# A change to a kernel

A Trainium2 kernel in raw Bass. Each change is traced through the code before it is run; then its result is given, and at the end why.

## The inputs

From the reference program:

~~~python
kernel_name = 'mk_macaron_d1_jaxref_r8_9af496'
~~~

The reference program's inputs, by name, type and shape:

~~~text
L0_attn_x: float32 [16, 256, 128]
L0_attn_W_in: float32 [256, 128]
L0_attn_conv_w: float32 [128, 1, 5]
L0_attn_conv_b: float32 [128]
L0_attn_a_param: float32 [128]
L0_attn_W_out: float32 [128, 128]
L0_attn_ln_w: float32 [128]
L0_attn_ln_b: float32 [128]
L0_ffn_router_weight: float32 [32, 128]
L0_ffn_router_bias: float32 [32]
L0_ffn_gate_w: float32 [32, 64, 128]
L0_ffn_up_w: float32 [32, 64, 128]
L0_ffn_down_w: float32 [32, 128, 64]
L0_ffn_shared_gate_w: float32 [128, 128]
L0_ffn_shared_up_w: float32 [128, 128]
L0_ffn_shared_down_w: float32 [128, 128]
~~~

## The kernel

This version passes the check below. Parts that the changes do not touch are left out, as marked.

~~~python
from contextlib import ExitStack
import concourse.bass as bass
from concourse import mybir
F32 = mybir.dt.float32
F32R = mybir.dt.float32r
I32 = mybir.dt.int32
ALU = mybir.AluOpType
ACT = mybir.ActivationFunctionType
AX = mybir.AxisListType
P = 128
SEQS, SEQ = 16, 256
BLK = 512
NBLK = SEQS * SEQ // BLK
TT = BLK // P
SB = BLK // SEQ
E, I = 32, 64
NPAIR = E * I // P
NT = NPAIR + 1
NG, PG = 4, E // 4
GTOP, TOP = 2, 4
SCALE = 2.5
# ... lines 22 to 24 left out
FAR, GONE = -2.0e38, -3.0e38
LAG = 3
# ... lines 27 to 39 stand in the diff
        self.engine, self.sem, self.base, self.n = engine, sem, base, 0
    def done(self, instruction):
        instruction.then_inc(self.sem, 1)
        self.n += 1
    def wait(self):
        self.engine.wait_ge(self.sem, self.base + self.n)
def macaron_kernel(nc, x, W_in, conv_w, conv_b, a_param, W_out, ln_w, ln_b, router_w, router_b,
# ... lines 47 to 49 left out
    with ExitStack() as ctx:
        def sb(name, shape, dt=F32):
            return ctx.enter_context(nc.sbuf_tensor(name, shape, dt))
        def psum(name):
# ... lines 54 to 72 stand in the diff
        beat_at = sb("beat_at", [P, NG, NG])
        bias_b = sb("bias_b", [P, E])
# ... lines 75 to 79 left out
        cbias_half = sb("cbias_half", [P, 1])
        a_raw = sb("a_raw", [P, 1])
# ... lines 82 to 88 stand in the diff
        hid_lo = [sb(f"hid_lo{n}", [P, BLK], F32R) for n in range(RING)]
        LN = (1, 2, 3, 4)
        stats = {k: sb(f"stats{k}", [P, TT, 6]) for k in LN}
        meanvar = {k: sb(f"meanvar{k}", [P, TT, 2]) for k in LN}
# ... lines 93 to 110 left out
        x2 = [sb(f"x2_{n}", [P, TT, P]) for n in range(3)]
# ... lines 112 to 116 left out
        conv = [sb("conv0", [P, SB, SEQ]), sb("conv1", [P, SB, SEQ])]
# ... lines 118 to 144 left out
        masked = sb("masked", [P, TT, E + TOP])
        top8 = sb("top8", [P, TT, 8])
        replaced = sb("replaced", [P, TT, E + TOP])
# ... lines 148 to 156 stand in the diff
        dve_const = sem("dve_const")
        a_done = sem("a_done")
# ... lines 159 to 165 stand in the diff
        weighted_done = sem("weighted_done")
        hid_done = sem("hid_done")
# ... lines 168 to 181 left out
        route = {k: sem(f"route{k}") for k in (1, 4)}
        route_transposed = {k: sem(f"route_transposed{k}") for k in (1, 4)}
        wT_done = {k: sem(f"wT_done{k}") for k in (1, 4)}
# ... lines 185 to 196 left out
        res_done = sem("res_done")
        x1_b_done = sem("x1_b_done")
        scaled_done = sem("scaled_done")
        x2_done = sem("x2_done")
# ... lines 201 to 249 stand in the diff
                return (at(NORM4, b - 1) + at(ROUTE4, b - 2) + at(OUTPUT, b - 3)
                        + (at(NEXT, b + 1) if b < NBLK - 1 else []))
            return at(CHAIN, b + 2) + at(PREPARE, b + 3)
        def due(steps, name, slot):
            return [b for step, when, b in steps if step == name and when == slot]
        def parts_due(steps, name, slot):
# ... lines 256 to 262 stand in the diff
        setup_banks = [gate_ps[0], gate_ps[1], up_ps[0], up_ps[1]]
        def setup_bank(n):
            return setup_banks[n % len(setup_banks)][:, :]
        def first_tile(k, b):
            return ORDER.index((k, b)) * NT
        def first_pair(k, b):
            return ORDER.index((k, b)) * NPAIR
        @block.sync
        def _(sp):
            def load_x_ln(b):
                if b > 0:
                    sp.wait_ge(ln_normed[1], b)
                sp.dma_start(x_ln[:, :, :], x_blk[b]).then_inc(x_ln_loaded, 16)
            def load_x_res(b):
# ... lines 277 to 282 stand in the diff
            load_x_ln(0)
            sp.dma_start(raw[:, WIN_G:WOUT, :], W_in.rearrange("(n p) h -> p n h", p=P))\
              .then_inc(raw_loaded[0], 16)
            sp.dma_start(raw[:, WOUT, :], W_out).then_inc(raw_loaded[0], 16)
            sp.wait_ge(dve_const, 1)
            sp.dma_start(raw[0:E, WROUTER, :], router_w).then_inc(raw_loaded[0], 16)
            gate_v = gate_w.rearrange("e i h -> (e i) h").rearrange("(n p) h -> p n h", p=P)
            up_v = up_w.rearrange("e i h -> (e i) h").rearrange("(n p) h -> p n h", p=P)
# ... lines 291 to 299 stand in the diff
                    sp.dma_start(bias_b[:, :], router_b.partition_broadcast(P)).then_inc(vec_loaded, 16)
                    sp.dma_start(lnw_b[:, :], ln_w.partition_broadcast(P)).then_inc(vec_loaded, 16)
                    sp.dma_start(lnb_b[:, :], ln_b.partition_broadcast(P)).then_inc(vec_loaded, 16)
                    sp.dma_start(taps[:, :], conv_w.rearrange("d o k -> d (o k)")).then_inc(vec_loaded, 16)
                    sp.dma_start(cbias[:, :], conv_b.unsqueeze(1)).then_inc(vec_loaded, 16)
                    sp.dma_start(a_raw[:, :], a_param.unsqueeze(1)).then_inc(vec_loaded, 16)
# ... lines 306 to 322 stand in the diff
            def hidden_low(k, b, j):
                n = first_tile(k, b) + j
                s = n % RING
                pool.wait_ge(hid_hi_done, n + 1)
                for half in range(2):
# ... lines 328 to 331 left out
            def norm_scale(k, b):
# ... lines 333 to 337 left out
                st.wait()
                st.done(nc.gpsimd.tensor_tensor(rstd[k][:, :], var_eps[k][:, :], neg_half[:, :], ALU.pow))
                st.wait()
# ... lines 341 to 346 left out
            def unit(k, m):
                steps = steps_beside(k, m)
                for j in range(NT):
# ... lines 350 to 356 left out
                    for b in due(steps, "add ffn 4", j):
                        output_add(b)
                    for b in due(steps, "norm 4", j):
                        norm_scale(4, b)
                    for b in due(steps, "norm 2", j):
                        norm_scale(2, b)
                    for b in due(steps, "add ln_b", j):
                        bc = lnb_b[:, :].unsqueeze(1).broadcast_to([P, TT, P])
                        nc.gpsimd.tensor_tensor(x1_b[:, :, :], x1[:, :, :], bc, ALU.add).then_inc(x1_b_done, 1)
                    for b in due(steps, "y low", j):
                        pool.wait_ge(y_hi_done, b + 1)
                        nc.gpsimd.tensor_tensor(y_lo[:, :], y[:, :], y_hi[:, :].bitcast(F32),
                                                ALU.subtract).then_inc(y_lo_done, 1)
                    for b in due(steps, "norm 1", j):
                        norm_scale(1, b)
                    hidden_low(k, m, j)
            const = Steps(pool, pool_const, 0)
# ... lines 374 to 377 left out
            const.wait()
            const.done(nc.gpsimd.affine_select(out=ident[:, :], in_=zeros[:, :], fill=1.0,
                                               compare_op=ALU.not_equal, base=0,
                                               pattern=[[-1, P]], channel_multiplier=1))
            assert const.n == 4
            norm_scale(1, 0)
# ... lines 384 to 401 stand in the diff
            output_add(NBLK - 1)
        @block.scalar
        def _(act):
            def weight_high(n):
                act.wait_ge(w_transposed, n + 1)
                nc.scalar.activation(wt_hi[:, 4 * n:4 * n + 4, :].rearrange("p n c -> p (n c)"),
# ... lines 408 to 418 stand in the diff
                act.wait_ge(hid_done, n + 1)
                if n >= RING:
                    act.wait_ge(down_done, n - RING + 1)
                nc.scalar.activation(hid_hi[s][:, :], hid[s][:, :], ACT.Copy).then_inc(hid_hi_done, 1)
            def ffn_copy(k, b):
                act.wait_ge(down_done, first_tile(k, b) + NT)
                nc.scalar.activation(ffn_sb[k][:, :], down_ps[:, :], ACT.Copy).then_inc(ffn_copied[k], 1)
            def halve_ffn(b):
# ... lines 427 to 429 left out
                nc.scalar.activation(ffn_half[:, :, :], side_td, ACT.Copy, scale=0.5).then_inc(halved_done, 1)
            def xT_high(k, b):
                act.wait_ge(xn_transposed[k], b + 1)
                nc.scalar.activation(hi_of(k, b), side[:, :], ACT.Copy).then_inc(xT_hi_done[k], 1)
            def silu_logits(k, b):
                act.wait_ge(route[k], b * ROUTE + 2)
                nc.scalar.activation(logit_silu[:, :, :], logit[:, :, :], ACT.Silu)\
# ... lines 437 to 443 stand in the diff
                    last = nc.scalar.activation(normed[k][:, t, :], src[:, t, :], ACT.Identity,
                                                bias=shift[k][:, t:t + 1], scale=rstd[k][:, t:t + 1])
                last.then_inc(ln_normed[k], 1)
            def unit(k, m, before):
                steps = steps_beside(k, m)
# ... lines 449 to 455 stand in the diff
                        hidden_high(k, m, j - 1)
                    for b in due(steps, "normalise 3", j):
                        normalise(3, b, res)
                    for b in due(steps, "copy ffn 4", j):
# ... lines 460 to 484 left out
                    for b in due(steps, "copy value", j):
# ... lines 486 to 492 left out
                        nc.scalar.activation(conv[0][:, :, :], val_pad[:, :, 0:SEQ], ACT.Identity,
                                             bias=cbias_half[:, 0:1], scale=taps_half[:, 0:1])\
                          .then_inc(first_tap_done, 1)
# ... lines 496 to 503 stand in the diff
                    normalise(1, 0, x_ln)
                if n == 1:
# ... lines 506 to 509 left out
                    silu_logits(1, 0)
# ... lines 511 to 516 stand in the diff
            ffn_copy(4, NBLK - 1)
            halve_ffn(NBLK - 1)
        @block.vector
        def _(dve):
            V = nc.vector
            def weight_low(n):
                dve.wait_ge(w_hi_done, n + 1)
                V.tensor_tensor(wt_lo[:, 4 * n:4 * n + 4, :].rearrange("p n c -> p (n c)"), setup_bank(n),
                                wt_hi[:, 4 * n:4 * n + 4, :].rearrange("p n c -> p (n c)").bitcast(F32),
# ... lines 526 to 548 stand in the diff
                last.then_inc(ln_stats[k], 1)
# ... lines 550 to 559 left out
            def route_logits(k, b, st):
                dve.wait_ge(logits_ready[k], b + 1)
                st.done(V.tensor_scalar(tiny[:, :, :], side_te, -1e-9, 1e-8, ALU.is_ge, ALU.mult))
                st.wait()
                st.done(V.tensor_tensor(logit[:, :, :], tiny[:, :, :], side_te, ALU.add))
                st.wait()
                st.done(V.reciprocal(logit_inv[:, :, :], logit[:, :, :]))
                st.wait()
            def route_part(k, b, st, part):
                if part == 0:
                    dve.wait_ge(logit_silu_done[k], b + 1)
                    st.wait()
                    st.done(V.tensor_tensor(score[:, :, :], logit_silu[:, :, :], logit_inv[:, :, :], ALU.mult))
                    st.wait()
                    st.done(V.tensor_tensor(biased[:, :, :], score[:, :, :],
                                            bias_b[:, :].unsqueeze(1).broadcast_to([P, TT, E]), ALU.add))
                if part == 1:
                    st.wait()
# ... lines 578 to 580 left out
                    st.wait()
# ... lines 582 to 584 left out
                if part == 2:
                    st.wait()
# ... lines 587 to 589 left out
                    st.wait()
                    st.done(V.tensor_tensor(lo1b[:, :, :], lo2[:, :, 0:1], lo2[:, :, 1:2], ALU.max))
                if part == 3:
                    st.wait()
                    st.done(V.tensor_tensor(lo1[:, :, :], lo1a[:, :, :], lo1b[:, :, :], ALU.max))
                    st.wait()
                    st.done(V.tensor_tensor(gsum[:, :, :].rearrange("p t g -> p (t g)").unsqueeze(2),
                                            hi1[:, :, :], lo1[:, :, :], ALU.add))
                if part == 4:
                    st.wait()
# ... lines 600 to 603 left out
                    st.wait()
# ... lines 605 to 607 left out
                if part == 5:
                    st.wait()
                    st.done(V.tensor_reduce(grank[:, :], beats[:, :, :], AX.X, ALU.add))
                    st.wait()
                    st.done(V.tensor_scalar(gmask[:, :], grank[:, :], float(GTOP), -1.0, ALU.is_lt, ALU.mult))
                if part == 6:
                    st.wait()
# ... lines 615 to 619 left out
                if part == 7:
                    st.wait()
# ... lines 622 to 625 left out
                if part == 8:
                    st.wait()
                    st.done(V.memset(top8[:, :, TOP:8], FAR))
                    st.wait()
# ... lines 630 to 633 left out
                if part == 9:
                    st.wait()
                    st.done(V.scalar_tensor_tensor(chosen[:, :, 0:E], replaced[:, :, 0:E], (FAR + GONE) / 2,
                                                   score[:, :, :], ALU.is_lt, ALU.mult))
                    st.wait()
                    st.done(V.tensor_reduce(wsum[:, :], chosen[:, :, :], AX.X, ALU.add))
                if part == 10:
# ... lines 641 to 654 stand in the diff
                if t == 1:
                    dve.wait_ge(first_tap_done, i + 1)
                else:
                    st.wait()
                st.done(V.scalar_tensor_tensor(conv[t % 2][:, :, :], src, taps_half[:, t:t + 1],
                                               conv[(t + 1) % 2][:, :, :], ALU.mult, ALU.add))
            def gate_value(i, st):
                dve.wait_ge(mix_gate_done, i + 1)
                st.wait()
# ... lines 664 to 666 left out
            def recur(i, st):
                st.wait()
# ... lines 669 to 672 left out
            def beside(slot, steps, routing, mixing):
# ... lines 674 to 678 left out
                for b in due(steps, "mixer sum", slot):
                    dve.wait_ge(mix_out_ready, b + 1)
                    V.tensor_tensor(res[:, :, :], side_td, normed[2][:, :, :], ALU.add).then_inc(res_done, 1)
                for b in due(steps, "stats 3", slot):
                    dve.wait_ge(res_done, b + 1)
                    norm_stats(3, res)
                for b in due(steps, "x2", slot):
# ... lines 686 to 689 left out
                    V.tensor_tensor(x2[b % 3][:, :, :], scaled[:, :, :], x1_b[:, :, :], ALU.add)\
                     .then_inc(x2_done, 1)
                for b in due(steps, "stats 4", slot):
                    dve.wait_ge(x2_done, b + 1)
# ... lines 694 to 724 left out
            def unit(k, m):
                steps = steps_beside(k, m)
                routing = mixing = None
                for name, _, b in steps:
                    if name == "logits 1":
                        routing = Steps(dve, route[1], b * ROUTE)
                    if name == "logits 4":
                        routing = Steps(dve, route[4], b * ROUTE)
# ... lines 733 to 739 stand in the diff
                    beside(j + 0.5, steps, routing, mixing)
            const = Steps(dve, dve_const, 0)
            const.done(V.memset(raw[:, WROUTER, :], 0.0))
            const.done(V.memset(val_pad[:, :, :], 0.0))
# ... lines 744 to 750 stand in the diff
            first = Steps(dve, route[1], 0)
            for n in range(4):
                if n == 3:
                    route_logits(1, 0, first)
                weight_low(n)
# ... lines 756 to 762 stand in the diff
                route_part(1, 0, first, part)
# ... lines 764 to 766 left out
            const.done(V.tensor_scalar(taps_half[:, :], taps[:, :], 0.5, None, ALU.mult))
            const.done(V.tensor_scalar(cbias_half[:, :], cbias[:, :], 0.5, None, ALU.mult))
            dve.wait_ge(a_done, 1)
            const.wait()
            const.done(V.tensor_scalar(decay[:, :], ones[:, :], a_tanh[:, 0:1], None, ALU.mult))
            const.wait()
            const.done(V.memset(decay[:, :].rearrange("p (s t) -> p s t", s=SB)[:, :, 0:1], 0.0))
            const.wait()
# ... lines 775 to 777 left out
        def _(pe):
            def product(dst, w, moving_hi, moving_lo, w_lo, start, stop):
                nc.tensor.matmul(dst, w, moving_hi, start=start, stop=False)
                nc.tensor.matmul(dst, w, moving_lo, start=False, stop=False)
                return nc.tensor.matmul(dst, w_lo, moving_hi, start=False, stop=stop)
            def weights(n):
                pe.wait_ge(raw_loaded[n], {0: 48, NBATCH - 1: 48}.get(n, 16))
# ... lines 785 to 818 stand in the diff
                n = first_tile(k, b) + j
                s = n % RING
                w = down_tile(j)
                if j == 0 and n > 0:
                    before = ORDER[n // NT - 1]
                    pe.wait_ge(ffn_copied[before[0]], before[1] + 1)
# ... lines 825 to 828 left out
                nc.tensor.matmul(down_ps[:, :], wt_hi[:, w, :], hid_lo[s][:, :], start=False,
                                 stop=(j == NT - 1)).then_inc(down_done, 1)
            def transpose4(src, done):
                for t in range(TT):
                    last = nc.tensor.transpose(side[:, t * P:(t + 1) * P], src(t), ident[:, :])
                last.then_inc(done, 1)
# ... lines 835 to 840 left out
            def router(k, b):
                pe.wait_ge(xT_lo_done[k], b + 1)
                w_hi, w_lo = wt_hi[:, WROUTER, 0:E], wt_lo[:, WROUTER, 0:E]
                for t in range(TT):
                    rows = slice(t * P, (t + 1) * P)
                    x_hi, x_lo = hi_of(k, b)[:, rows], lo_of(k, b)[:, rows]
                    nc.tensor.matmul(side_te[:, t, :], x_hi, w_hi, start=True, stop=False)
                    nc.tensor.matmul(side_te[:, t, :], x_hi, w_lo, start=False, stop=False)
                    last = nc.tensor.matmul(side_te[:, t, :], x_lo, w_hi, start=False, stop=True)
# ... lines 850 to 856 stand in the diff
                    nc.tensor.matmul(side[:, rows], y_hi[:, rows], wt_hi[:, WOUT, :], start=True, stop=False)
                    nc.tensor.matmul(side[:, rows], y_hi[:, rows], wt_lo[:, WOUT, :], start=False, stop=False)
                    last = nc.tensor.matmul(side[:, rows], y_lo[:, rows], wt_hi[:, WOUT, :],
                                            start=False, stop=True)
                last.then_inc(mix_out_ready, 1)
            def unit(k, m, before, side_read):
                steps = steps_beside(k, m)
# ... lines 864 to 873 stand in the diff
                        down(k, m, j - LAG)
                    for b in due(steps, "transpose ffn 4", j):
                        pe.wait_ge(*side_read)
                        transpose_ffn(4, b)
                        side_read = (halved_done, b + 1)
                    for b in due(steps, "transpose 1", j):
                        pe.wait_ge(*side_read)
                        transpose_norm(1, b)
                        side_read = (xT_lo_done[1], b + 1)
                    for b in due(steps, "transpose ffn 1", j):
                        pe.wait_ge(*side_read)
                        transpose_ffn(1, b)
                        side_read = (ffn_added[1], b + 1)
                    for b in due(steps, "router 1", j):
                        pe.wait_ge(*side_read)
                        router(1, b)
                        side_read = (route[1], b * ROUTE + LOGITS_READ)
                    for b in due(steps, "router 4", j):
                        pe.wait_ge(*side_read)
                        router(4, b)
                        side_read = (route[4], b * ROUTE + LOGITS_READ)
                    for b in due(steps, "transpose 4", j):
                        pe.wait_ge(*side_read)
                        transpose_norm(4, b)
                        side_read = (xT_lo_done[4], b + 1)
                    for b in due(steps, "transpose 2", j):
                        pe.wait_ge(*side_read)
                        transpose_norm(2, b)
                        side_read = (xT_lo_done[2], b + 1)
                    for b in due(steps, "mixer gate", j):
                        pe.wait_ge(*side_read)
# ... lines 905 to 907 left out
                        side_read = (mix_gate_done, b + 1)
                    for b in due(steps, "mixer value", j):
                        pe.wait_ge(*side_read)
                        product(side[:, :], wt_hi[:, WIN_V, :], xT_hi[2][:, :], xT_lo[2][:, :], wt_lo[:, WIN_V, :],
                                True, True).then_inc(mix_val_ready, 1)
                        side_read = (mix_val_done, b + 1)
                    for b in due(steps, "mixer out", j):
                        pe.wait_ge(*side_read)
# ... lines 916 to 921 stand in the diff
            weights(1)
            transpose_norm(1, 0)
            weights(2)
            pe.wait_ge(w_lo_done, 1)
            router(1, 0)
# ... lines 927 to 935 stand in the diff
                down(4, NBLK - 1, j)
            pe.wait_ge(*side_read)
            transpose_ffn(4, NBLK - 1)
# ... lines 939 to 956 left out
~~~

## The check

Each version is built for the chip and then run in the instruction-level simulator with its race detector on. The run must end, and the outputs must be finite and agree with the reference within bounds. A version can fail by a data race, a semaphore race, a deadlock, NaN or inf, wrong values, a read of memory that it has not written, or a refusal by the build. The simulator fills memory that was never written with NaN and refuses most reads of bytes that still belong to an earlier tile. The race detector takes semaphore waits and drains, with what follows from them, as order. Queue order serves between TensorE's matmuls and transposes, except in the row-tile case below; on another engine it does not order a compute instruction's write after an earlier compute instruction's read, whatever the distance. It also counts as data races, when nothing orders them, two engines on one PSUM bank and 32-partition quadrant, reads included; two matmuls from different row tiles of one tiling mode into one bank and quadrant; and two Pool instructions in which different Q7 cores both read or both write the same 16 partitions, the cores being counted from each operand's start partition. A wait on an engine's compute instruction covers its earlier compute instructions. Most reads of SBUF or PSUM bytes last written under another tensor's name are refused, padding included.

## Change 1, to the kernel above

~~~diff
--- before.py
+++ after.py
@@ -27,13 +27,20 @@
 ORDER = [(1, 0), (1, 1), (1, 2)] + [f for b in range(NBLK - 3) for f in ((4, b), (1, b + 3))]
 ORDER += [(4, NBLK - 3), (4, NBLK - 2), (4, NBLK - 1)]
 RING = 3
+BANKS = 3
 NBATCH = 14
+def pair_tile(q):
+    return 4 + 12 * (q // 4) + q % 4
+SHARED = 52
 def gate_tile(j):
-    return 4 + 12 * (j // 4) + j % 4 if j < NPAIR else 52
+    return pair_tile(j - 1) if j else SHARED
 def up_tile(j):
-    return gate_tile(j) + (4 if j < NPAIR else 1)
+    return gate_tile(j) + (4 if j else 1)
 def down_tile(j):
-    return gate_tile(j) + (8 if j < NPAIR else 2)
+    return gate_tile(j) + (8 if j else 2)
+CHUNKS = ((0, 2), (2, 6), (6, 11), (11, 16))
+def chunk_of(q):
+    return next(c for c, (lo, hi) in enumerate(CHUNKS) if lo <= q < hi)
 WIN_G, WIN_V, WOUT, WROUTER = 0, 1, 2, 3
 class Steps:
     def __init__(self, engine, sem, base):
@@ -54,19 +61,19 @@
             return ctx.enter_context(nc.psum_tensor(name, [P, BLK], F32))
         def sem(name):
             return ctx.enter_context(nc.semaphore(name))
-        gate_ps = [psum("gate_ps0"), psum("gate_ps1")]
-        up_ps = [psum("up_ps0"), psum("up_ps1")]
-        wb_ps = [psum("wb_ps0"), psum("wb_ps1")]
+        gate_ps = [psum(f"gate_ps{n}") for n in range(BANKS)]
+        up_ps = [psum(f"up_ps{n}") for n in range(BANKS)]
         down_ps = psum("down_ps")
         side = psum("side")
         side_td = side[:, :].rearrange("p (t d) -> p t d", t=TT)
         side_te = side_td[:, :, 0:E]
-        raw = sb("raw", [P, NBATCH * 4, P])
+        raw = sb("raw", [P, NPAIR * 4, P])
+        wb = raw[:, :, :].rearrange("p (q c) d -> p q (c d)", q=NPAIR)
+        wT_hbm = nc.dram_tensor("wT_hbm", [E, BLK], F32, kind="Internal").ap()
         wt_hi = sb("wt_hi", [P, NBATCH * 4, P], F32R)
         wt_lo = sb("wt_lo", [P, NBATCH * 4, P], F32R)
         ident = sb("ident", [P, P])
         zeros = sb("zeros", [P, P])
-        pick = sb("pick", [P, NPAIR, P], F32R)
         neg_half = sb("neg_half", [P, TT])
         eps = sb("eps", [P, TT])
         hold = sb("hold", [P, 7])
@@ -82,7 +89,7 @@
         a_tanh = sb("a_tanh", [P, 1])
         ones = sb("ones", [P, BLK])
         decay = sb("decay", [P, BLK])
-        silu_sb = [sb("silu_sb0", [P, BLK]), sb("silu_sb1", [P, BLK])]
+        silu_sb = sb("silu_sb", [P, BLK])
         weighted = [sb("weighted0", [P, BLK]), sb("weighted1", [P, BLK])]
         hid = [sb(f"hid{n}", [P, BLK]) for n in range(RING)]
         hid_hi = [sb(f"hid_hi{n}", [P, BLK], F32R) for n in range(RING)]
@@ -148,9 +155,8 @@
         chosen = sb("chosen", [P, TT, E + 1])
         wsum = sb("wsum", [P, TT])
         winv = sb("winv", [P, TT])
-        weight = sb("weight", [P, TT, E])
-        w_tok = sb("w_tok", [P, TT, P], F32R)
-        wT = {k: sb(f"wT{k}", [P, BLK], F32R) for k in (1, 4)}
+        w_tok = sb("w_tok", [P, E, TT])
+        wT = {k: sb(f"wT{k}", [P, P]) for k in (1, 4)}
         raw_loaded = [sem(f"raw_loaded{n}") for n in range(NBATCH)]
         vec_loaded = sem("vec_loaded")
         pool_const = sem("pool_const")
@@ -159,7 +165,8 @@
         w_transposed = sem("w_transposed")
         w_hi_done = sem("w_hi_done")
         w_lo_done = sem("w_lo_done")
-        wb_ready = sem("wb_ready")
+        wT_stored = sem("wT_stored")
+        wb_loaded = [sem(f"wb_loaded{c}") for c in range(len(CHUNKS))]
         gate_ready = sem("gate_ready")
         up_ready = sem("up_ready")
         silu_done = sem("silu_done")
@@ -201,49 +208,59 @@
         x3_free = sem("x3_free")
         def at(table, b):
             return [(name, slot, b) for name, slot in table.items()]
-        FIRST = {"norm 1": 0, "normalise 1": 0, "transpose 1": 3, "xT high 1": 3, "xT low 1": 3.5, "router 1": 5,
-                 "logits 1": 5.5, "silu logits 1": 6, "route 1": (6.5, 7, 8, 8.5, 9, 9.5, 10, 10.5, 11, 12, 13)}
-        NEXT = {"stats 1": 8, "meanvar 1": 8.5, "norm 1": 10, "normalise 1": 12}
+        FIRST = {"norm 1": 0, "normalise 1": 0, "transpose 1": 2, "xT high 1": 2, "xT low 1": 2.5, "router 1": 3,
+                 "logits 1": 3.5, "silu logits 1": 4, "route 1": (4.5, 5, 5.5, 6, 6.5, 7, 7.5, 8, 9, 9.5, 10),
+                 "weights 1": 12}
+        NEXT = {"stats 1": 11.5, "meanvar 1": 12, "norm 1": 13, "normalise 1": 14}
         PREPARE = {"transpose 1": 1, "xT high 1": 1, "xT low 1": 1.5, "router 1": 2, "logits 1": 2.5,
-                   "silu logits 1": 3, "route 1": (4.5, 5, 5.5, 6, 6.5, 8, 8.5, 9, 9.5, 12.5, 13.5)}
+                   "silu logits 1": 3, "route 1": (4, 4.5, 5.5, 6, 6.5, 7, 8, 8.5, 9, 9.5, 10), "weights 1": 12}
         CHAIN = {"copy ffn 1": 2, "transpose ffn 1": 3, "add ffn 1": 3.5, "stats 2": 4, "meanvar 2": 4,
                  "norm 2": 4, "normalise 2": 5, "add ln_b": 9, "transpose 2": 7, "xT high 2": 7,
                  "xT low 2": 7.5, "mixer gate": 9, "tanh gate": 9, "mixer value": 10, "copy value": 10,
-                 "conv": (10.5, 11, 11.5, 12, 12.5, 13), "y high": 13, "y low": 13,
-                 "mixer out": 15, "mixer sum": 15.5, "stats 3": 16.5}
-        NORM4 = {"meanvar 3": 0, "norm 3": 0, "normalise 3": 1, "scale 3": 2, "x2": 3, "stats 4": 3.5,
-                 "meanvar 4": 4, "norm 4": 4, "normalise 4": 5, "transpose 4": 7, "xT high 4": 7, "xT low 4": 7.5}
-        ROUTE4 = {"router 4": 5, "logits 4": 5.5, "silu logits 4": 6,
-                  "route 4": (6.5, 7, 8, 9, 9.5, 10, 10.5, 11, 12, 12.5, 13)}
+                 "conv": (11, 11.5, 12, 12.5, 13, 13.5), "y high": 14, "y low": 14,
+                 "mixer out": 16, "mixer sum": 16.5}
+        NORM4 = {"stats 3": 0, "meanvar 3": 0.5, "norm 3": 1, "normalise 3": 2.5, "scale 3": 3, "x2": 4.5, "stats 4": 5,
+                 "meanvar 4": 5, "norm 4": 6, "normalise 4": 7, "transpose 4": 14, "xT high 4": 14, "xT low 4": 14.5}
+        ROUTE4 = {"router 4": 1, "logits 4": 1.5, "silu logits 4": 2,
+                  "route 4": (2.5, 3.5, 5.5, 6, 6.5, 7, 8, 8.5, 9, 9.5, 10.5), "weights 4": 12}
         OUTPUT = {"copy ffn 4": 2, "transpose ffn 4": 3, "halve ffn": 3, "add ffn 4": 6}
         PREPARE2 = {"stats 1": 0.5, "meanvar 1": 0.5, "norm 1": 1, "normalise 1": 2, "transpose 1": 4, "xT high 1": 4,
                     "xT low 1": 4.5, "router 1": 5, "logits 1": 5.5, "silu logits 1": 6,
-                    "route 1": (6.5, 7, 8, 8.5, 9, 9.5, 13.5, 14, 14.5, 15, 16)}
-        CHAIN1 = {**CHAIN, "mixer out": 16, "mixer sum": 16.5}
-        del CHAIN1["stats 3"]
-        NORM4_0 = {**NORM4, "transpose 4": 5, "xT high 4": 5, "xT low 4": 5.5}
-        ROUTE4_0 = {"router 4": 8, "logits 4": 8.5, "silu logits 4": 9,
-                    "route 4": (9, 9.5, 10, 11, 11.5, 12, 13.5, 14, 14.5, 15, 15.5)}
-        NORM4_1 = {"stats 3": 0, "meanvar 3": 0.5, "norm 3": 1, "normalise 3": 2, "scale 3": 3, "x2": 4.5,
-                   "stats 4": 5, "meanvar 4": 5, "norm 4": 6, "normalise 4": 7, "transpose 4": 12, "xT high 4": 12,
-                   "xT low 4": 12.5}
-        ROUTE4_6 = {"router 4": 1, "logits 4": 1.5, "silu logits 4": 2,
-                    "route 4": (4.5, 5, 5.5, 6, 6.5, 8, 8.5, 9, 9.5, 12.5, 13.5)}
-        ROUTE4_7 = {"router 4": 9, "logits 4": 9.5, "silu logits 4": 10,
-                    "route 4": (10.5, 11, 11.5, 11.5, 12, 12.5, 13, 13.5, 14, 14.5, 14.5)}
+                    "route 1": (6.5, 7, 7.5, 8, 8.5, 9, 9.5, 10, 10.5, 11, 11.5), "weights 1": 13}
+        NORM4_0 = {**NORM4, "transpose 4": 8, "xT high 4": 8, "xT low 4": 8.5, "scale 3": 2, "x2": 3, "stats 4": 3.5,
+                   "meanvar 4": 3.5, "norm 4": 4, "normalise 4": 5}
+        ROUTE4_0 = {"router 4": 9, "logits 4": 9.5, "silu logits 4": 10,
+                    "route 4": (10.5, 11, 11.5, 12, 12.5, 13, 13.5, 14, 14.5, 15, 15.5), "weights 4": 16}
+        CHAIN1 = {**CHAIN, "transpose 2": 10, "xT high 2": 10, "xT low 2": 10.5, "mixer gate": 12, "tanh gate": 12,
+                  "mixer value": 13, "copy value": 13, "conv": (16, 16, 16.5, 16.5, 16.5, 16.5)}
+        REST1 = {}
+        for step in ("y high", "y low", "mixer out", "mixer sum"):
+            del CHAIN1[step]
+        REST1 = {"y high": 1, "y low": 1, "mixer out": 4, "mixer sum": 4.5, "stats 3": 10.5}
+        NORM4_1 = {"meanvar 3": 10.5, "norm 3": 11, "normalise 3": 12, "scale 3": 13, "x2": 14.5,
+                   "stats 4": 15, "meanvar 4": 15, "norm 4": 16, "normalise 4": 16}
+        XT4_1 = {"transpose 4": 1, "xT high 4": 1, "xT low 4": 1.5}
+        ROUTE4_1 = {"router 4": 2, "logits 4": 2.5, "silu logits 4": 3,
+                    "route 4": (3.5, 4, 5.5, 6, 6.5, 7, 8, 8.5, 9, 9.5, 10.5), "weights 4": 12}
+        NORM4_7 = {"stats 3": 0, "meanvar 3": 0, "norm 3": 0, "normalise 3": 1, "scale 3": 1, "x2": 2, "stats 4": 2.5,
+                   "meanvar 4": 2.5, "norm 4": 3, "normalise 4": 4, "transpose 4": 6, "xT high 4": 6, "xT low 4": 6.5}
+        ROUTE4_7 = {"router 4": 7, "logits 4": 7.5, "silu logits 4": 8,
+                    "route 4": (8.5, 9, 9.5, 10, 10.5, 11, 11, 11.5, 12, 12.5, 12.5), "weights 4": 14}
         def steps_beside(k, b):
             if (k, b) == (1, 0):
                 return at(FIRST, 1)
             if (k, b) == (1, 1):
                 return at(CHAIN, 0) + at(PREPARE2, 2)
             if (k, b) == (1, 2):
-                return at(CHAIN1, 1) + at(NORM4_0, 0) + at(ROUTE4_0, 0) + at(NEXT, 3)
+                return at(NORM4_0, 0) + at(ROUTE4_0, 0) + at(CHAIN1, 1) + at(NEXT, 3)
             if (k, b) == (4, 0):
-                return at(NORM4_1, 1) + at(CHAIN, 2) + at(PREPARE, 3)
+                return at(REST1, 1) + at(NORM4_1, 1) + at(CHAIN, 2) + at(PREPARE, 3)
+            if (k, b) == (1, 3):
+                return at(XT4_1, 1) + at(ROUTE4_1, 1) + at(NORM4, 2) + at(OUTPUT, 0) + at(NEXT, 4)
             if (k, b) == (4, NBLK - 3):
-                return at(CHAIN, NBLK - 1) + at(ROUTE4_6, NBLK - 2)
+                return at(CHAIN, NBLK - 1) + at(ROUTE4, NBLK - 2)
             if (k, b) == (4, NBLK - 2):
-                return at(NORM4, NBLK - 1) + at(ROUTE4_7, NBLK - 1) + at(OUTPUT, NBLK - 3)
+                return at(NORM4_7, NBLK - 1) + at(ROUTE4_7, NBLK - 1) + at(OUTPUT, NBLK - 3)
             if (k, b) == (4, NBLK - 1):
                 return at(OUTPUT, NBLK - 2)
             if k == 1:
@@ -256,7 +273,7 @@
             return [(part, b) for step, when, b in steps if step == name
                     for part, part_slot in enumerate(when) if part_slot == slot]
         PARTS = 11
-        ROUTE = 30
+        ROUTE = 28
         LOGITS_READ = 2
         MIX = K + 1
         block = ctx.enter_context(nc.Block())
@@ -277,6 +294,23 @@
                 if b > 0:
                     sp.wait_ge(ffn_added[1], b)
                 sp.dma_start(x_res[:, :, :], x_blk[b]).then_inc(x_res_loaded, 16)
+            def broadcast_weights(k, b):
+                u = ORDER.index((k, b))
+                sp.wait_ge(wT_done[k], b + 1)
+                if u == 0:
+                    sp.wait_ge(w_transposed, NBATCH)
+                else:
+                    for loaded in wb_loaded:
+                        sp.wait_ge(loaded, u * 32)
+                sp.dma_start(wT_hbm.rearrange("e (t p) -> (e t) p", t=TT), wT[k][:, :]).then_inc(wT_stored, 16)
+                sp.wait_ge(wT_stored, u * 16 + 16)
+                for c, (lo, hi) in enumerate(CHUNKS):
+                    if u > 0:
+                        sp.wait_ge(weighted_done, (u - 1) * NPAIR + hi)
+                    for half in range(2):
+                        rows = wT_hbm.rearrange("(q h) t -> h q t", h=2)[half, lo:hi, :]
+                        sp.dma_start(wb[half * I:half * I + I, lo:hi, :], rows.partition_broadcast(I))\
+                          .then_inc(wb_loaded[c], 16)
             def store(b):
                 sp.wait_ge(ffn_added[4], b + 1)
                 sp.dma_start(out_blk[b], x3[:, :, :]).then_inc(x3_free, 16)
@@ -291,9 +325,9 @@
             down_v = down_w.rearrange("e h i -> h e i")
             for q in range(4):
                 for n, (tile, view) in enumerate(((gate_tile, gate_v), (up_tile, up_v))):
-                    sp.dma_start(raw[:, tile(4 * q):tile(4 * q) + 4, :], view[:, 4 * q:4 * q + 4, :])\
+                    sp.dma_start(raw[:, tile(4 * q + 1):tile(4 * q + 1) + 4, :], view[:, 4 * q:4 * q + 4, :])\
                       .then_inc(raw_loaded[1 + 3 * q + n], 16)
-                dst = raw[:, down_tile(4 * q):down_tile(4 * q) + 4, :]
+                dst = raw[:, down_tile(4 * q + 1):down_tile(4 * q + 1) + 4, :]
                 sp.dma_start(dst.rearrange("p n (e i) -> p (n e) i", e=2), down_v[:, 8 * q:8 * q + 8, :])\
                   .then_inc(raw_loaded[3 + 3 * q], 16)
                 if q == 0:
@@ -306,17 +340,27 @@
             for n, w in enumerate((sh_gate, sh_up, sh_down)):
                 sp.dma_start(raw[:, 52 + n, :], w).then_inc(raw_loaded[NBATCH - 1], 16)
             load_x_res(0)
-            load_x_ln(2)
-            load_x_res(1)
-            load_x_ln(3)
-            load_x_res(2)
-            for b in range(4, NBLK):
-                load_x_ln(b)
-                load_x_res(b - 1)
-                store(b - 4)
-            load_x_res(NBLK - 1)
-            for b in range(NBLK - 4, NBLK):
-                store(b)
+            broadcast_weights(1, 0)
+            for u, (k, m) in enumerate(ORDER):
+                if (k, m) == (1, 0):
+                    load_x_ln(2)
+                elif (k, m) == (1, 1):
+                    load_x_res(1)
+                    load_x_ln(3)
+                elif (k, m) == (1, 2):
+                    load_x_res(2)
+                elif k == 1:
+                    store(m - 3)
+                elif m < NBLK - 4:
+                    load_x_ln(m + 4)
+                    load_x_res(m + 3)
+                elif m == NBLK - 4:
+                    load_x_res(NBLK - 1)
+                elif m > NBLK - 3:
+                    store(m - 1)
+                if u + 1 < len(ORDER):
+                    broadcast_weights(*ORDER[u + 1])
+            store(NBLK - 1)
             sp.wait_ge(x3_free, 16 + 16 * NBLK)
         @block.gpsimd
         def _(pool):
@@ -384,18 +428,7 @@
             const.done(nc.gpsimd.affine_select(
                 out=beat_at[:, :, :], in_=zeros[:, 0:NG * NG].rearrange("p (g h) -> p g h", g=NG),
                 fill=1e-37, compare_op=ALU.is_gt, base=0, pattern=[[1, NG], [-1, NG]], channel_multiplier=0))
-            spread = [[-2, NPAIR], [-1, 2], [0, I]]
-            as_rows = lambda t: t[:, :, :].rearrange("p n (e i) -> p n e i", e=2)
-            const.done(nc.gpsimd.affine_select(out=as_rows(pick),
-                                               in_=zeros[:, :].rearrange("p (e i) -> p e i", e=2).unsqueeze(1)
-                                               .broadcast_to([P, NPAIR, 2, I]), fill=1.0,
-                                               compare_op=ALU.not_equal, base=0,
-                                               pattern=spread, channel_multiplier=1))
-            const.wait()
-            const.done(nc.gpsimd.affine_select(out=as_rows(pick), in_=as_rows(pick).bitcast(F32), fill=1.0,
-                                               compare_op=ALU.not_equal, base=-E,
-                                               pattern=spread, channel_multiplier=1))
-            assert const.n == 7
+            assert const.n == 5
             pool.wait_ge(vec_loaded, 16 * 6)
             for k, m in ORDER:
                 unit(k, m)
@@ -408,11 +441,11 @@
                                      setup_bank(n), ACT.Copy).then_inc(w_hi_done, 1)
             def silu_tile(k, b, j):
                 n = first_tile(k, b) + j
-                s = n % 2
                 act.wait_ge(gate_ready, n + 1)
-                if n >= 2:
-                    act.wait_ge(hid_done, n - 1)
-                nc.scalar.activation(silu_sb[s][:, :], gate_ps[s][:, :], ACT.Silu).then_inc(silu_done, 1)
+                if j == 0 and n > 0:
+                    act.wait_ge(hid_done, n - NT + 1)
+                bank = gate_ps[n % BANKS]
+                nc.scalar.activation(bank[:, :] if j else silu_sb[:, :], bank[:, :], ACT.Silu).then_inc(silu_done, 1)
             def hidden_high(k, b, j):
                 n = first_tile(k, b) + j
                 s = n % RING
@@ -437,7 +470,10 @@
                   .then_inc(logit_silu_done[k], 1)
             def wT_copy(k, b):
                 act.wait_ge(route_transposed[k], b + 1)
-                nc.scalar.activation(wT[k][:, :], side[:, :], ACT.Copy).then_inc(wT_done[k], 1)
+                u = ORDER.index((k, b))
+                if u > 0:
+                    act.wait_ge(wT_stored, u * 16)
+                nc.scalar.activation(wT[k][:, :], side[:, 0:P], ACT.Copy).then_inc(wT_done[k], 1)
             def normalise(k, b, src):
                 act.wait_ge(ln_scale[k], b * 4 + 4)
                 for t in range(TT):
@@ -449,7 +485,6 @@
                 for j in range(NT):
                     silu_tile(k, m, j)
                     if j == 0:
-                        wT_copy(k, m)
                         if before is not None:
                             hidden_high(*before, NT - 1)
                     else:
@@ -496,8 +531,12 @@
                     for b in due(steps, "y high", j):
                         act.wait_ge(mix, b * MIX + MIX)
                         nc.scalar.activation(y_hi[:, :], y[:, :], ACT.Copy).then_inc(y_hi_done, 1)
+                    for b in due(steps, "weights 1", j):
+                        wT_copy(1, b)
+                    for b in due(steps, "weights 4", j):
+                        wT_copy(4, b)
             act.wait_ge(pool_const, 1)
-            nc.scalar.activation(silu_sb[0][:, 0:1], zeros[:, 0:1], ACT.Silu)
+            nc.scalar.activation(silu_sb[:, 0:1], zeros[:, 0:1], ACT.Silu)
             for n in range(NBATCH):
                 weight_high(n)
                 if n == 0:
@@ -511,6 +550,7 @@
                 if n == 6:
                     act.wait_ge(vec_loaded, 16 * 6)
                     nc.scalar.activation(a_tanh[:, :], a_raw[:, :], ACT.Tanh).then_inc(a_done, 1)
+            wT_copy(1, 0)
             for u, (k, m) in enumerate(ORDER):
                 unit(k, m, ORDER[u - 1] if u else None)
             hidden_high(4, NBLK - 1, NT - 1)
@@ -526,23 +566,22 @@
                                 ALU.subtract).then_inc(w_lo_done, 1)
             def weigh_tile(k, b, j):
                 n = first_tile(k, b) + j
-                s = n % 2
                 dve.wait_ge(silu_done, n + 1)
-                dve.wait_ge(wb_ready, first_pair(k, b) + j + 1)
-                V.tensor_tensor(weighted[s][:, :], silu_sb[s][:, :], wb_ps[j % 2][:, :], ALU.mult)\
+                dve.wait_ge(wb_loaded[chunk_of(j - 1)], n // NT * 32 + 32)
+                V.tensor_tensor(weighted[j % 2][:, :], gate_ps[n % BANKS][:, :], wb[:, j - 1, :], ALU.mult)\
                  .then_inc(weighted_done, 1)
             def hidden_tile(k, b, j):
                 n = first_tile(k, b) + j
-                s = n % 2
                 dve.wait_ge(up_ready, n + 1)
-                if j < NPAIR:
-                    dve.wait_ge(weighted_done, first_pair(k, b) + j + 1)
+                if j:
+                    dve.wait_ge(weighted_done, first_pair(k, b) + j)
                 else:
                     dve.wait_ge(silu_done, n + 1)
                 if n >= RING:
                     dve.wait_ge(hid_lo_done, n - RING + 1)
-                factor = weighted[s] if j < NPAIR else silu_sb[s]
-                V.tensor_tensor(hid[n % RING][:, :], factor[:, :], up_ps[s][:, :], ALU.mult).then_inc(hid_done, 1)
+                factor = weighted[j % 2] if j else silu_sb
+                V.tensor_tensor(hid[n % RING][:, :], factor[:, :], up_ps[n % BANKS][:, :], ALU.mult)\
+                 .then_inc(hid_done, 1)
             def norm_stats(k, src):
                 for t in range(TT):
                     last = V.bn_stats(stats[k][:, t, :], src[:, t, :])
@@ -641,14 +680,9 @@
                     st.wait()
                     st.done(V.reciprocal(winv[:, :], wsum[:, :]))
                     st.wait()
-                    st.done(V.scalar_tensor_tensor(weight[:, :, :], chosen[:, :, 0:E], SCALE,
+                    st.done(V.scalar_tensor_tensor(w_tok[:, :, :].rearrange("p e t -> p t e"), chosen[:, :, 0:E], SCALE,
                                                    winv[:, :].unsqueeze(2).broadcast_to([P, TT, E]),
                                                    ALU.mult, ALU.mult))
-                    st.wait()
-                    st.done(V.tensor_copy(w_tok[:, :, 0:E], weight[:, :, :]))
-                    st.wait()
-                    st.done(V.tensor_tensor(w_tok[:, :, E:2 * E], weight[:, :, :], w_tok[:, :, 0:E].bitcast(F32),
-                                            ALU.subtract))
                     assert st.n == ROUTE
             def conv_tap(i, st, t):
                 src = val_pad[:, :, t:t + SEQ]
@@ -733,7 +767,7 @@
                     if name == "conv":
                         mixing = Steps(dve, mix, b * MIX)
                 for j in range(NT):
-                    if j < NPAIR:
+                    if j > 0:
                         weigh_tile(k, m, j)
                     beside(j, steps, routing, mixing)
                     hidden_tile(k, m, j)
@@ -744,7 +778,6 @@
             const.done(V.memset(masked[:, :, :], FAR))
             const.done(V.memset(ones[:, :], 1.0))
             const.done(V.memset(chosen[:, :, E:E + 1], 1e-20))
-            const.done(V.memset(w_tok[:, :, :].bitcast(F32), 0.0))
             dve.wait_ge(x_ln_loaded, 16)
             norm_stats(1, x_ln)
             norm_meanvar(1, 0)
@@ -756,7 +789,7 @@
                 if n == 1:
                     xT_low(1, 0)
             dve.wait_ge(vec_loaded, 16 * 6)
-            dve.wait_ge(pool_const, 7)
+            dve.wait_ge(pool_const, 5)
             for part in range(PARTS):
                 for n in range(4 + 2 * part, min(6 + 2 * part, NBATCH)):
                     weight_low(n)
@@ -785,34 +818,28 @@
                 if n >= len(setup_banks):
                     pe.wait_ge(w_lo_done, n - len(setup_banks) + 1)
                 for t in range(4):
-                    if 4 * n + t <= down_tile(NPAIR):
+                    if 4 * n + t <= down_tile(0):
                         last = nc.tensor.transpose(setup_bank(n)[:, t * P:(t + 1) * P], raw[:, 4 * n + t, :],
                                                    ident[:, :])
                     else:
                         last = nc.tensor.transpose(setup_bank(n)[:, t * P:(t + 1) * P], raw[:, WROUTER, :],
                                                    ident[:, :])
                 last.then_inc(w_transposed, 1)
-            def spread_weights(k, b, j):
-                r = first_pair(k, b) + j
-                if r >= 2:
-                    pe.wait_ge(weighted_done, r - 1)
-                nc.tensor.matmul(wb_ps[j % 2][:, :], pick[:, j, :], wT[k][:, :], start=True, stop=True)\
-                  .then_inc(wb_ready, 1)
+            def bank_free(n):
+                before = n - BANKS
+                if before >= 0 and before % NT == 0:
+                    pe.wait_ge(silu_done, before + 1)
+                elif before >= 0:
+                    pe.wait_ge(weighted_done, before // NT * NPAIR + before % NT)
             def up_tiles(k, b, j):
                 n = first_tile(k, b) + j
-                s = n % 2
-                if n >= 2:
-                    pe.wait_ge(silu_done, n - 1)
+                s = n % BANKS
                 g, u = gate_tile(j), up_tile(j)
+                bank_free(n)
                 product(gate_ps[s][:, :], wt_hi[:, g, :], hi_of(k, b), lo_of(k, b), wt_lo[:, g, :],
                         True, True).then_inc(gate_ready, 1)
-                if j == 1:
-                    pe.wait_ge(wT_done[k], b + 1)
-                    spread_weights(k, b, 0)
-                if 0 < j < NPAIR:
-                    spread_weights(k, b, j)
-                if n >= 2:
-                    pe.wait_ge(hid_done, n - 1)
+                if n >= BANKS:
+                    pe.wait_ge(hid_done, n - BANKS + 1)
                 product(up_ps[s][:, :], wt_hi[:, u, :], hi_of(k, b), lo_of(k, b), wt_lo[:, u, :],
                         True, True).then_inc(up_ready, 1)
             def down(k, b, j):
@@ -850,7 +877,8 @@
                 last.then_inc(logits_ready[k], 1)
             def transpose_route(k, b):
                 pe.wait_ge(route[k], b * ROUTE + ROUTE)
-                transpose4(lambda t: w_tok[:, t, :].bitcast(F32), route_transposed[k])
+                nc.tensor.transpose(side[:, 0:P], w_tok[:, :, :].rearrange("p e t -> p (e t)"), ident[:, :])\
+                  .then_inc(route_transposed[k], 1)
             def mixer_out(b):
                 for t in range(TT):
                     rows = slice(t * P, (t + 1) * P)
@@ -864,10 +892,6 @@
                 pe.wait_ge(xT_lo_done[k], m + 1)
                 for j in range(NT):
                     up_tiles(k, m, j)
-                    if j == 0:
-                        pe.wait_ge(*side_read)
-                        transpose_route(k, m)
-                        side_read = (wT_done[k], m + 1)
                     if j < LAG and before is not None:
                         down(*before, NT - LAG + j)
                     if j >= LAG:
@@ -916,6 +940,14 @@
                         pe.wait_ge(y_lo_done, b + 1)
                         mixer_out(b)
                         side_read = (res_done, b + 1)
+                    for b in due(steps, "weights 1", j):
+                        pe.wait_ge(*side_read)
+                        transpose_route(1, b)
+                        side_read = (wT_done[1], b + 1)
+                    for b in due(steps, "weights 4", j):
+                        pe.wait_ge(*side_read)
+                        transpose_route(4, b)
+                        side_read = (wT_done[4], b + 1)
                 return side_read
             pe.wait_ge(pool_const, 4)
             weights(0)
@@ -927,9 +959,9 @@
             weights(3)
             for n in range(4, NBATCH):
                 weights(n)
-            pe.wait_ge(pool_const, 7)
             pe.wait_ge(w_lo_done, NBATCH)
-            side_read = (route[1], LOGITS_READ)
+            transpose_route(1, 0)
+            side_read = (wT_done[1], 1)
             for u, (k, m) in enumerate(ORDER):
                 side_read = unit(k, m, ORDER[u - 1] if u else None, side_read)
             for j in range(NT - LAG, NT):
~~~

### Trace

1. The diff, in order.
 - Three banks per ring (`BANKS = 3`). The shared tile moves to j = 0, and `CHUNKS` splits the 16 pairs.
 - PSUM: `wb_ps` goes, and `gate_ps` and `up_ps` become three each. `raw` has 64 tiles and is aliased by `wb`. `wT_hbm` appears and `pick` goes.
 - `silu_sb` is single, `weight` goes, `w_tok` is [P,E,TT], and `wT` is [P,P].
 - Semaphores: `wT_stored` and `wb_loaded[4]` are new, `wb_ready` goes.
 - Schedule tables are rewritten, ROUTE goes from 30 to 28, and CHAIN1 is split with REST1 going to unit (4,0).
 - SP gets `broadcast_weights` and a new load/store order.
 - Pool constants are 5. ACT does silu in place in PSUM and has a moved `wT_copy`. DVE weighs from `gate_ps` and `wb`. PE gets `bank_free` and one route transpose.

2. Space. PSUM holds 3+3+1+1 = 8 banks of 2 KiB. In SBUF `raw` grows 4096 B while `pick` frees 8192 B and other tiles shrink, so the total falls.

3. Tiles. For j = 0: 52, 53, 54. For j = 1: `pair_tile(0)` = 4, with 8 and 12. For j = 16: 43, 47, 51. Batch 13 transposes 52..54, and tile 55 takes the WROUTER branch, since `down_tile(0)` = 54. The loads use `tile(4*q+1)`, giving 4, 16, 28, 40, which matches.

4. Does `wb` overwrite weights not yet transposed? At u = 0 SP waits `w_transposed` ≥ 14, and each count follows PE's reads of its batch. The tensor name stays `raw`. Closed.

5. Weight layout. `w_tok[p,e,t]` transposes to row 4e+t, column p. The HBM view `(e t) p` puts it at [e, t*128+p]. `"(q h) t -> h q t"` picks expert 2q+half for partitions half*64.., as the pair weights are laid out. Writes to `w_tok` cover all 128 columns. The route count drops by two, 30 to 28.

6. Broadcast semaphores. Each `wb_loaded[c]` gets two DMAs of 16 per unit, and DVE waits for u*32+32. SP waits for u*32 on all four before rewriting `wT_hbm`, so no increments mix. The store is awaited at u*16+16 before it is read back. Overwriting `wb` chunk c waits `weighted_done` ≥ (u-1)*16+hi. ACT rewrites `wT[k]` after `wT_stored` ≥ u*16. All ordered.

7. `w_tok` rewritten while PE reads it? The next route waits `logits_ready`, whose router follows the earlier `transpose_route` on PE, where matmuls complete in order. Closed.

8. Gate banks. For n = 3, before = 0 and PE waits `silu_done` 1. For n = 4, before = 1 and PE waits `weighted_done` 1. For n = 20, before = 17 and PE waits `silu_done` 18. For n = 56, before = 53 and PE waits 3*16+2 = 50. Each is the last reader of that gate bank. Up banks wait `hid_done` n-2. These hold.

9. `weighted[j%2]` is rewritten at n after an earlier hidden tile, `hidden_tile(n-2)` at the latest, reads it on the same queue. DVE waits `silu_done` n+1. ACT ran `hidden_high(n-2)` first, which waited `hid_done` n-1. Ordered. `silu_sb` is guarded by `hid_done` n-NT+1, the previous shared tile.

10. SP liveness. At (4,0) SP does `load_x_ln(4)`, needing `ln_normed[1]` ≥ 4. Block 3 is normalised in (1,2) at slot 14. `load_x_res(3)` needs `ffn_added[1]` ≥ 3, and block 2 is added in (4,0) at 3.5. At (1,3) `store(0)` needs output 0 from slot 6. No cycle appears.

11. Split mixer, block 1. Conv is at 16 and 16.5 of (1,2), and y high and y low at slot 1 of (4,0). "mixer out" is at 4 and "mixer sum" at 4.5. Is `y` overwritten by block 2's recurrence? DVE waits `mix_out_ready` at 4.5, behind `y_lo_done`, well before 13.5. Safe.

12. What does "mixer sum" read? `V.tensor_tensor(res[:, :, :], side_td, normed[2][:, :, :], ALU.add)`. `normed[2]` is indexed by k only. In the same unit CHAIN runs for block 2 with "stats 2": 4, "norm 2": 4 and "normalise 2": 5, and `normalise` writes `normed[k][:, t, :]`. Is ACT's write at slot 5 ordered after DVE's read at 4.5?
 - `normalise` waits only `ln_scale[2]` ≥ 12. That comes from Pool at slot 4, after DVE's stats at slot 4, which precede the mixer sum in DVE's order.
 - ACT's `hidden_high(4,0,4)` waits `hid_done` 56. `hidden_tile(4)` precedes `beside(4.5)`.
 - ACT's `silu_tile` at j = 5 waits `gate_ready` 57. PE behind it waited `weighted_done` 50, and for the previous up tile `hid_done` 53.
 - PE waits `res_done` only at its next side step, "router 1"/"transpose 2" class; after slot 4 that is "transpose 2" at 7.
 No printed wait orders the pair. Before the change the sum was at 16.5 of (1,2), and `hid_done` of later tiles covered it. The lines around ACT's "normalise 2" call and Pool's first `norm_scale` lines are left out. The printed waits leave a write after read open across two engines.

13. `x1_b`, block 1. Pool writes it at slot 9 of (1,2). In (4,0) "add ln_b" for block 2 at slot 9 writes the same single `x1_b`, with no wait printed between the `for` and the instruction. NORM4_1 now places "x2" for block 1 at 14.5 of (4,0), where it was 4.5. DVE has by then waited `hid_lo_done` for tile 11, so Pool's slot 9 write is done. It is ordered, but x2 of block 1 then adds block 2's `x1_b`, so the values are wrong on every schedule.

14. Other blocks. Block b-1's `x1_b` is written in (4,b-3) and read at 4.5 of (1,b), before slot 9 of (4,b-2). NORM4_7 reads in (4,6), after CHAIN 7 in (4,5). Only block 1 is hit.

15. Weighing. The `normed[2]` conflict comes at slots 4.5 and 5 of (4,0), before the `x1_b` error at 14.5, which would show only in the final comparison. The race detector judges by order of waits, and the pair has none in the printed lines. The forecast is a data race first, with wrong values behind it should a hidden wait close the race.

Verdict before the run: it fails with a data race (chance of passing: 4 in 100).

### Result

The version deadlocked.

~~~text
DeadlockException: Deadlock detected!
simulate(): machine quiescent with 53 timeline(s) still parked — deadlock:
  core 0 I-136: parked on SemWait { wait: SyncWait { sync_type: semaphore, id: 138, ant_name: Some("ffn_added1"), wait_mode: sem_ge_imm, wait_value: Some(2), wait_reg: None }, receive_overhead_ns: 0 }
  core 0 I-1816: parked on SemWait { wait: SyncWait { sync_type: semaphore, id: 130, ant_name: Some("hid_done"), wait_mode: sem_ge_imm, wait_value: Some(38), wait_reg: None }, receive_overhead_ns: 4 }
  core 0 I-3889: parked on SemWait { wait: SyncWait { sync_type: semaphore, id: 185, ant_name: Some("scaled_done"), wait_mode: sem_ge_imm, wait_value: Some(1), wait_reg: None }, receive_overhead_ns: 7 }
  core 0 I-580: parked on SemWait { wait: SyncWait { sync_type: semaphore, id: 150, ant_name: Some("ln_normed3"), wait_mode: sem_ge_imm, wait_value: Some(1), wait_reg: None }, receive_overhead_ns: 35 }
[cut]
~~~

## Trying a fix

The printed part of the cut message shows `ln_normed3` ≥ 1, `scaled_done` ≥ 1, `hid_done` ≥ 38 and `ffn_added1` ≥ 2 all unmet. NORM4 puts "normalise 3" at 2.5 and NORM4_0 inherits it, but ACT asks `due` only at integers j. Block 0 is therefore never normalised. DVE stops in `beside(3)` of (1,2), before `hidden_tile(3)`, whose n = 37 gives `hid_done` 38. Block 1's add at 3.5 never comes, so SP's `load_x_res(2)` hangs. The repair takes an integer between "norm 3" at 1 and NORM4_0's "scale 3" at 2, hence 2. Steps 12 and 13 name two faults behind it. For block 2 in (4,0), "normalise 2" must follow the sum at 4.5, and "add ln_b" must follow "x2" at 14.5.

~~~diff
--- before.py
+++ after.py
@@ -220,5 +220,5 @@
                  "conv": (11, 11.5, 12, 12.5, 13, 13.5), "y high": 14, "y low": 14,
                  "mixer out": 16, "mixer sum": 16.5}
-        NORM4 = {"stats 3": 0, "meanvar 3": 0.5, "norm 3": 1, "normalise 3": 2.5, "scale 3": 3, "x2": 4.5, "stats 4": 5,
+        NORM4 = {"stats 3": 0, "meanvar 3": 0.5, "norm 3": 1, "normalise 3": 2, "scale 3": 3, "x2": 4.5, "stats 4": 5,
                  "meanvar 4": 5, "norm 4": 6, "normalise 4": 7, "transpose 4": 14, "xT high 4": 14, "xT low 4": 14.5}
         ROUTE4 = {"router 4": 1, "logits 4": 1.5, "silu logits 4": 2,
@@ -255,5 +255,6 @@
                 return at(NORM4_0, 0) + at(ROUTE4_0, 0) + at(CHAIN1, 1) + at(NEXT, 3)
             if (k, b) == (4, 0):
-                return at(REST1, 1) + at(NORM4_1, 1) + at(CHAIN, 2) + at(PREPARE, 3)
+                return (at(REST1, 1) + at(NORM4_1, 1) + at({**CHAIN, "normalise 2": 6, "add ln_b": 16}, 2)
+                        + at(PREPARE, 3))
             if (k, b) == (1, 3):
                 return at(XT4_1, 1) + at(ROUTE4_1, 1) + at(NORM4, 2) + at(OUTPUT, 0) + at(NEXT, 4)
~~~

ACT now issues "normalise 3" at slot 2 everywhere NORM4 serves. At slot 6 of (4,0) ACT has waited for `hidden_tile(5)`, which follows the mixer sum. At slot 16 Pool has waited through `hid_hi_done` for `hidden_tile(15)`, which follows "x2". "transpose 2" at 7 still follows, and block 3 rewrites `x1` only in (4,1). Left-out lines may hold another reader or a slot conflict, but no further cycle shows in the printed schedule. Chance of passing: 76 in 100.

The patched version passed the check.

The run confirms that "normalise 3" at 2 ends the deadlock; the patched version was not run on a chip. The patch cures the fault. "hence 2" is too strict: ACT asks for slot 1 too, and no printed wait rules it out. `NORM4_1` already puts "norm 4" and "normalise 4" in one slot. Slot 1 was not run. No run tested the move of "normalise 2" or of "add ln_b" alone. A wait on `res_done` before "normalise 2" at 5 would order that pair too. A wait on `x2_done` before "add ln_b" at 9 would not serve: it would hold Pool ahead of its own "scale 3" at 13, which "x2" at 14.5 needs, so it would deadlock.

## Why change 1 failed

The rule is the equality of slots in `due`, `step == name and when == slot`, and it comes from the code. ACT's loop runs over `for j in range(NT)`, while half slots exist for DVE, through `beside(j + 0.5, ...)`. Before the change `NORM4` held `"normalise 3": 1`, an integer, so ACT issued the step. A chip would hang too: the missing instruction is missing from the program, and the Trainium skill on debugging hangs lists unsatisfiable semaphore waits as a cause.

The trace in hindsight. Step 10, "No cycle appears", looked only at SP and took every scheduled step as issued. No step matched the slots in the tables with the loop that consumes them.

Step 15 ranked a conflict in (4, 0) first, though (1, 2) comes earlier in `ORDER`. The faults of steps 12 and 13 lie behind the deadlock, and the failing run did not reach them. The patched version removes both by moving steps in (4, 0). Its pass agrees with steps 12 and 13 as reasoning, though no run isolates either, and step 12 rests on the printed waits alone, since the lines around ACT's "normalise 2" call are left out.

To carry over. When a schedule table is looked up by exact slot equality, check each changed slot, inherited tables included, against the slots that its engine's loop asks for. A step with no match that no assert counts is dropped silently, and its waiters hang.
